# A change to a kernel

A Trainium2 kernel in raw Bass. Each change is traced through the code before it is run; then its result is given, and at the end why.

## The inputs

From the reference program:

~~~python
kernel_name = 'mk_macaron_d4_jaxref_r8_7e680e'
~~~

The reference program's inputs, by name, type and shape:

~~~text
L0_attn_x: float32 [4, 1024, 128]
L0_attn_Wq: float32 [128, 128]
L0_attn_Wk: float32 [128, 128]
L0_attn_Wv: float32 [128, 128]
L0_attn_Wfc: float32 [128, 128]
L0_ffn_router_w: float32 [8, 128]
L0_ffn_w1: float32 [8, 512, 128]
L0_ffn_b1: float32 [8, 512]
L0_ffn_w2: float32 [8, 128, 512]
L0_ffn_b2: float32 [8, 128]
L1_attn_w_qkv: float32 [128, 384]
L1_attn_w_out: float32 [128, 128]
L1_attn_b_out: float32 [128]
L1_ffn_w_gate: int32 [384, 128]
L1_ffn_w_up: int32 [384, 128]
L1_ffn_w_down: int32 [128, 384]
L2_attn_Wq: float32 [128, 128]
L2_attn_bq: float32 [128]
L2_attn_Wk: float32 [128, 128]
L2_attn_bk: float32 [128]
L2_attn_Wv: float32 [128, 128]
L2_attn_bv: float32 [128]
L2_attn_gamma: float32 []
L2_ffn_router_w: float32 [128, 8]
L2_ffn_router_b: float32 [8]
L2_ffn_w1: float32 [8, 128, 512]
L2_ffn_b1: float32 [8, 512]
L2_ffn_w2: float32 [8, 512, 128]
L2_ffn_b2: float32 [8, 128]
L3_attn_time_maa_x: float32 [128]
L3_attn_time_maa_w: float32 [128]
L3_attn_time_maa_k: float32 [128]
L3_attn_time_maa_v: float32 [128]
L3_attn_time_maa_r: float32 [128]
L3_attn_time_maa_g: float32 [128]
L3_attn_time_maa_w1: float32 [128, 160]
L3_attn_time_maa_w2: float32 [5, 32, 128]
L3_attn_time_decay: float32 [128]
L3_attn_time_decay_w1: float32 [128, 64]
L3_attn_time_decay_w2: float32 [64, 128]
L3_attn_time_faaaa: float32 [16, 8]
L3_attn_W_r: float32 [128, 128]
L3_attn_W_k: float32 [128, 128]
L3_attn_W_v: float32 [128, 128]
L3_attn_W_g: float32 [128, 128]
L3_attn_W_o: float32 [128, 128]
L3_attn_ln_gamma: float32 [128]
L3_attn_ln_beta: float32 [128]
L3_ffn_W_r: float32 [128, 128]
L3_ffn_W_k: float32 [128, 128]
L3_ffn_W_v: float32 [128, 128]
L3_ffn_mu_r: float32 [128]
L3_ffn_mu_k: float32 [128]
~~~

## The kernel

This version passes the check below. Parts that the changes do not touch are left out, as marked.

~~~python
from contextlib import ExitStack
import numpy as np
import concourse.bass as bass
import concourse.mybir as mybir
F32 = mybir.dt.float32
BF16 = mybir.dt.bfloat16
I32 = mybir.dt.int32
U32 = mybir.dt.uint32
ALU = mybir.AluOpType
ACT = mybir.ActivationFunctionType
AX = mybir.AxisListType
P = 128
B, S, D = 4, 1024, 128
T = B * S
CH = 512
# ... lines 16 to 92 left out
    n.banks = st.enter_context(nc.psum_tensor("bank", [P, 8, 512], F32))
    n.bank = [n.banks[:, i, :] for i in range(8)]
# ... lines 95 to 109 left out
class Norm:
    def __init__(self, nc, st, net, tag, dest, route, across=False, settled=False, joint=False, deep=False):
# ... lines 112 to 116 left out
        self.nc, self.net, self.dest, self.route = nc, net, dest, route
# ... lines 118 to 158 left out
    def view(self, t, c, width=D):
        if self.across:
            return t[:].rearrange("p (b n d) -> p b n d", b=B, d=width)[:, :, bass.ds(c, 1), :].rearrange(
# ... lines 162 to 167 left out
    def tile_at(self, c, i):
        return i * (NTT // B) + c if self.across else c * TPC + i
    def view3(self, t, c):
        if self.across:
            return t.rearrange("p (b n) r -> p b n r", b=B)[:, :, c, :]
# ... lines 173 to 293 left out
        nc, net = self.nc, self.net
# ... lines 295 to 394 left out
        nc, net = self.nc, self.net
# ... lines 396 to 456 left out
def every_sequence(body):
    for b in range(B):
# ... lines 459 to 746 left out
H = 16
HD = D // H
# ... lines 749 to 756 left out
    def __init__(self, nc, st, net, tag, dest, bank, across=False, bufs=3):
        self.nc, self.net, self.BUFS = nc, net, bufs
# ... lines 759 to 1064 left out
def swiglu_stage(nc, net, tag, src, dest, router, preload=(), after_experts=False):
# ... lines 1066 to 1245 left out
TPB = S // P
# ... lines 1247 to 1249 left out
NS = 6
KROWS = NS * HD
# ... lines 1252 to 1254 left out
LEAD = 2
# ... lines 1256 to 1259 left out
def slot(t, h, start, rows):
    at = (h // 2 % 2) * GROUP_ROWS + start
    return t[at:at + rows, (h // 4 * 2 + h % 2) % QRING, :]
NLOADS = len(Q_RUNS) + len(K_RUNS)
def load_head(net, sp, q_parts, k_parts, b, h):
    for parts, t, runs in ((q_parts, net.Q, Q_RUNS), (k_parts, net.K, K_RUNS)):
        for at, count, p, step in runs:
            rows = parts[p:p + (count if step else 1), h * HD:(h + 1) * HD, b * S:(b + 1) * S]
            sp.dma_start(slot(t, h, at * HD, count * HD),
                         rows if step else rows.broadcast_to([count, HD, S])).then_inc(net.heads_loaded[h % HRING], 16)
def rope_stage(nc, net, tag, src, q_parts, k_parts):
    with Scope(nc) as st:
# ... lines 1272 to 1288 left out
        def _(sp):
# ... lines 1290 to 1301 left out
            for hf in range(HPB):
                sp.wait_ge(stored[hf], 16 * 2 * NPART * B)
# ... lines 1304 to 1336 left out
        def _(pool):
            nc.gpsimd.memset(net.v1[:], 1.0).then_inc(set_up, 1)
            nc.gpsimd.memset(net.K[:], 1.0)
            nc.gpsimd.memset(net.Q[:], 0.0).then_inc(heads_clear, 1)
# ... lines 1341 to 1362 left out
def attention_stage(nc, net, tag, dest, q_parts, k_parts, router):
    with Scope(nc) as st:
# ... lines 1365 to 1368 left out
        PAIRS = TPB // 2
# ... lines 1370 to 1373 left out
        UNITS = B * H
        MCOLS = MROWS * TPB
# ... lines 1376 to 1378 left out
        nm = part.sb("nm", [P, NMRING, TPB])
        rem = part.sb("m_rem", [P, 2, TPB])
        mcols = part.sb("m_cols", [P, NMRING, MROWS, TPB], BF16)
        ident16 = part.sb("ident16", [P, P], BF16)
        mparts = part.sb("m_parts", [MCOLS, 2, P], BF16)
        rd = part.sb("rden", [P, 2, TPB, HEADS_SUMMED])
        vb = part.sb("vb", [P, H, TPB, VCOL])
        sums = part.sb("sums", [P, CH])
        pv_sel = part.sb("pv_sel", [P, HPB * SUM_COLS])
        o = part.sb("o", [P, 2, TPB, D])
# ... lines 1389 to 1392 left out
        (sel_loaded, v_clear, v_ready, a_ready, a_used, nm_split, split_step, s_ready, s_used, pv_step, sums_kept,
         over_step, y_added) = (part.sem(k) for k in (
             "sel_loaded", "v_clear", "v_ready", "a_ready", "a_used", "nm_split", "split_step", "s_ready", "s_used",
# ... lines 1396 to 1399 left out
        def a_bank(n):
            return net.banks[:, 2 * (n % 2):2 * (n % 2) + 2, :]
# ... lines 1402 to 1416 left out
        def ahead(b, h):
            if h < H:
                return b, h
            return None if is_last(b, B) else (b + 1, h - H)
        def before(b, h):
            if h > 0:
                return b, h - 1
            return None if is_first(b) else (b - 1, H - 1)
        def chunk(b, hf):
            return b * HPB + hf
        def p_at(b, h, kt):
            return ((b * H + h) * TPB + kt) % RING
        a_place, s_place = {}, {("max", 0, 0): 0}
        for v in range(LEAD):
            for qt in range(TPB):
                a_place["row", *divmod(v, H), qt] = len(a_place)
        for u in range(UNITS):
            b, h = divmod(u, H)
            for kt in range(TPB):
                if u + LEAD < UNITS:
                    a_place["row", *divmod(u + LEAD, H), kt] = len(a_place)
                for hf in range(HPB):
                    s_place["score", b, h, kt, hf] = len(s_place)
                if kt == TURN_AT and u + 1 < UNITS:
                    s_place["max", *divmod(u + 1, H)] = len(s_place)
                if kt == GATHER_AT and u > 0 and closes((u - 1) % H):
                    a_place["sums", *divmod(u - 1, H)] = len(a_place)
                if kt == END_AT and b > 0:
                    if h in (0, 1):
                        s_place["o", b - 1, h] = len(s_place)
                    if h in (2, 3):
                        a_place["y", b - 1, h - 2] = len(a_place)
                    if h in (5, 7):
                        s_place["xn", b - 1, h // 7] = len(s_place)
        a_place["sums", B - 1, H - 1] = len(a_place)
        for hf in range(HPB):
            s_place["o", B - 1, hf] = len(s_place)
        for hf in range(HPB):
            a_place["y", B - 1, hf] = len(a_place)
        for hf in range(HPB):
            s_place["xn", B - 1, hf] = len(s_place)
        @block.sync
        def _(sp):
            def rows(b, h):
                sp.wait_ge(s_used, s_place["max", b, h] + 1)
                for n in range(MROWS):
                    dst = slot(net.Q, h, KROWS + n, 1).rearrange("r (a t) -> r a t", t=P)
                    sp.dma_start(dst, mparts[n * TPB:(n + 1) * TPB, h % 2, :]).then_inc(m_rows[h % 2], 16)
            def body(b):
                for h in range(H):
                    rows(b, h)
                    fetched = ahead(b, h + HRING - 1)
                    if fetched:
                        last = before(b, h)
                        if last:
                            sp.wait_ge(s_ready, s_place["score", *last, TPB - 1, HPB - 1] + 1)
                        load_head(net, sp, q_parts, k_parts, *fetched)
            sp.dma_start(pv_sel[:], net.ins["pv_sel"]).then_inc(sel_loaded, 16)
            weights = expert_weights(net, "L2")
            for dst, w in weights:
                sp.dma_start(dst[:], w).then_inc(experts, 16)
            every_sequence(body)
            sp.wait_ge(experts, 16 * len(weights))
            for n in range(HRING):
                sp.wait_ge(loaded[n], 16 * NLOADS * B * H // HRING)
            for n in range(2):
                sp.wait_ge(m_rows[n], 16 * MROWS * B * H // 2)
        @block.tensor
        def _(pe):
            def take_a(n):
                need(pe, a_used, n - 1)
                return a_bank(n)
            def take_s(n):
                need(pe, s_used, n - 2)
                return s_bank(n)
            def big(b, h, qt, hf):
                if qt == 0 and hf == 0:
                    pe.wait_ge(loaded[h % HRING], (b * (H // HRING) + h // HRING + 1) * 16 * NLOADS)
                n = a_place["row", b, h, qt]
                out = take_a(n) if hf == 0 else a_bank(n)
                ins = nc.tensor.matmul(out[:, hf, :], slot(net.Q, h, 0, KROWS)[:, qt * P:(qt + 1) * P],
# ... lines 1498 to 1503 stand in the diff
                pe.wait_ge(nm_split, v + 1)
                nc.tensor.matmul(out[0:MCOLS, 0:P], mcols[:, v % NMRING].rearrange("p n q -> p (n q)"), ident16[:],
                                 start=True, stop=True).then_inc(s_ready, 1)
            def small(b, h, kt, hf):
                if kt == 0 and hf == 0:
                    pe.wait_ge(m_rows[h % 2], (b * (H // 2) + h // 2 + 1) * 16 * MROWS)
                out = take_s(s_place["score", b, h, kt, hf])
                nc.tensor.matmul(out[:], slot(net.K, h, 0, KROWS + MROWS)[:, kt * P:(kt + 1) * P],
                                 slot(net.Q, h, 0, KROWS + MROWS)[:, hf * CH:(hf + 1) * CH],
                                 start=True, stop=True).then_inc(s_ready, 1)
            def pv(row):
                unit, half = divmod(row, TPB)
                pair, half = divmod(half, 2)
                b, h = divmod(unit, H)
                if pair == 0 and half == 0:
                    pe.wait_ge(v_ready, unit + 1)
                    need(pe, sums_kept, closed(unit - 1))
                if half == 0:
                    pe.wait_ge(s_used, s_place["score", b, h, 2 * pair + 1, HPB - 1] + 1)
                cols = slice(half * CH // 2, (half + 1) * CH // 2)
                for odd in range(2):
                    kt = 2 * pair + odd
                    for hf in range(HPB):
                        at = (odd * HPB + hf) * VCOL
                        q = pT[:, p_at(b, h, kt), hf * CH:(hf + 1) * CH]
                        ins = nc.tensor.matmul(pv_bank[at:at + VCOL, cols], vb[:, h, kt, :], q[:, cols],
                                               start=(opens(h) and pair == 0 and half == 0), stop=(closes(h) and pair == PAIRS - 1),
                                               skip_group_check=True)
                if half == 1:
                    ins.then_inc(pv_step, 1)
            def gather(b, h):
                done = closed(b * H + h)
                if done == 1:
                    pe.wait_ge(sel_loaded, 16)
                pe.wait_ge(sums_kept, done)
                out = take_a(a_place["sums", b, h])
                W = HPB * SUM_COLS
                for i in range(TPC):
                    ins = nc.tensor.matmul(out[:, 0, i * W:(i + 1) * W], sums[:, i * P:(i + 1) * P],
                                           pv_sel[:], start=True, stop=True)
                ins.then_inc(a_ready, 1)
            def turn_o(b, hf):
                out = take_s(s_place["o", b, hf])
                pe.wait_ge(a_used, a_place["sums", b, H - 1] + 1)
                for i in range(TPC):
                    ins = nc.tensor.transpose(out[:, i * P:(i + 1) * P], o[:, b % 2, i * HPB + hf, :], net.ident[:])
                ins.then_inc(s_ready, 1)
            def project(b, hf):
                out = take_a(a_place["y", b, hf])
                pe.wait_ge(s_used, s_place["o", b, hf] + 1)
                for i in range(TPC):
                    t = slice(hf * CH + i * P, hf * CH + (i + 1) * P)
                    ins = nc.tensor.matmul(out[:, 0, i * P:(i + 1) * P], oT[:, t], net.L1_wout[:], start=True, stop=True)
                ins.then_inc(a_ready, 1)
            def turn_norm(b, hf):
                out = take_s(s_place["xn", b, hf])
                pe.wait_ge(norm.xn_ready, chunk(b, hf) + 1)
                rows = norm.turned_rows(chunk(b, hf))
                for i in range(TPC):
                    ins = nc.tensor.transpose(out[:, i * P:(i + 1) * P], rows[:, i, :], net.ident[:])
                ins.then_inc(s_ready, 1)
            def end_of_sequence(b, h):
                if h in (0, 1):
                    turn_o(b, h)
                if h in (2, 3):
                    project(b, h - 2)
                if h in (5, 7):
                    turn_norm(b, h // 7)
            def body(b):
                if is_first(b):
                    for h in range(LEAD):
                        for qt in range(TPB):
                            for hf in range(HPB):
                                big(b, h, qt, hf)
                            if h == 1 and qt == 3:
                                turn(b, 0)
                for h in range(H):
                    fetched, last, turned = ahead(b, h + LEAD), before(b, h), ahead(b, h + 1)
                    for kt in range(TPB):
# ... lines 1583 to 1588 stand in the diff
                        if (b * H + h) * TPB + kt >= PV_LAG:
                            pv((b * H + h) * TPB + kt - PV_LAG)
                        if kt == GATHER_AT and last and closes(last[1]):
                            gather(*last)
                        if kt == END_AT and not is_first(b):
                            end_of_sequence(b - 1, h)
            every_sequence(body)
            for row in range(UNITS * TPB - PV_LAG, UNITS * TPB):
                pv(row)
            gather(B - 1, H - 1)
            for h in range(H):
                end_of_sequence(B - 1, h)
        @block.scalar
        def _(act):
            def exp(b, h, kt):
                need(act, pv_step, ((b * H + h) * TPB + kt - RING) // 2 + 1)
                for hf in range(HPB):
                    n = s_place["score", b, h, kt, hf]
                    act.wait_ge(s_ready, n + 1)
                    nc.scalar.activation(pT[:, p_at(b, h, kt), hf * CH:(hf + 1) * CH], s_bank(n), ACT.Exp,
                                         scale=HD ** -0.5).then_inc(s_used, 1)
            def keep_max(b, h):
                n = s_place["max", b, h]
                need(act, m_rows[h % 2], (b * (H // 2) + h // 2) * 16 * MROWS)
                act.wait_ge(s_ready, n + 1)
                nc.scalar.activation(mparts[:, h % 2, :], s_bank(n)[0:MCOLS, 0:P], ACT.Copy).then_inc(s_used, 1)
            def evacuate(b, h):
                done = closed(b * H + h)
                act.wait_ge(pv_step, (b * H + h + 1) * PAIRS)
                if done > 1:
                    u = b * H + h - span(h)[2]
                    act.wait_ge(a_ready, a_place["sums", *divmod(u, H)] + 1)
                nc.scalar.activation(sums[:], pv_bank[:], ACT.Copy).then_inc(sums_kept, 1)
            def keep_o(b, hf):
                n = s_place["o", b, hf]
                if b > 0:
                    act.wait_ge(a_ready, a_place["y", b - 1, hf] + 1)
                act.wait_ge(s_ready, n + 1)
                nc.scalar.activation(oT[:, hf * CH:(hf + 1) * CH], s_bank(n), ACT.Copy).then_inc(s_used, 1)
            def keep_norm(b, hf):
                n = s_place["xn", b, hf]
                act.wait_ge(s_ready, n + 1)
                nc.scalar.activation(norm.view(dest, chunk(b, hf)), s_bank(n).rearrange("p (t d) -> p t d", d=D),
                                     ACT.Copy).then_inc(s_used, 1)
            def spread(b, hf, i):
                c = chunk(b, hf)
                if i == 0:
                    act.wait_ge(norm.shift_ready, c + 1)
                    if c > 0:
                        act.wait_ge(s_ready, s_place["xn", *divmod(c - 1, HPB)] + 1)
                rows, x = norm.turned_rows(c), norm.view(net.x, c)
                ins = nc.scalar.activation(rows[:, i, :], x[:, i, :], ACT.Identity, bias=norm.small(norm.shifts, c)[:, i:i + 1],
                                           scale=norm.rstd_at(c)[:, i:i + 1])
                if i == TPC - 1:
                    ins.then_inc(norm.xn_ready, 1)
            def end_of_sequence(b, h, kt):
                if kt == END_AT and h in (0, 1):
                    keep_o(b, h)
                if kt >= 4 and h in (4, 6):
                    spread(b, h // 6, kt - 4)
                if kt == END_AT and h in (5, 7):
                    keep_norm(b, h // 7)
            def body(b):
                if is_first(b):
                    keep_max(b, 0)
                for h in range(H):
                    last, turned = before(b, h), ahead(b, h + 1)
                    for kt in range(TPB):
                        exp(b, h, kt)
                        if kt == TURN_AT and turned:
                            keep_max(*turned)
                        if kt == PV_LAG - 1 and last and closes(last[1]):
                            evacuate(*last)
                        if not is_first(b):
                            end_of_sequence(b - 1, h, kt)
            every_sequence(body)
            evacuate(B - 1, H - 1)
            for h in range(H):
                for kt in range(TPB):
                    end_of_sequence(B - 1, h, kt)
        @block.gpsimd
        def _(pool):
            def split_max(b, h):
# ... lines 1672 to 1676 left out
                pool.wait_ge(a_used, a_place["row", b, h, TPB - 1] + 1)
# ... lines 1678 to 1684 left out
            def copy_v(b, h):
                need(pool, pv_step, ((b - 1) * H + h + 1) * PAIRS)
                nc.gpsimd.tensor_copy(vb[:, h, :, span(h)[1] * V1:(span(h)[1] + 1) * V1],
                                      net.v1[:, bass.ds(b * TPB, TPB), h * (HD + 1):(h + 1) * (HD + 1)]).then_inc(v_ready, 1)
# ... lines 1689 to 1693 left out
            def add_bias(b, hf):
# ... lines 1695 to 1697 left out
                pool.wait_ge(a_used, a_place["y", b, hf] + 1)
                nc.gpsimd.tensor_tensor(x3, x3, b_out, ALU.add).then_inc(norm.x_whole, 1)
            def body(b):
                if is_first(b):
# ... lines 1702 to 1704 left out
                    for h in range(LEAD):
                        copy_v(b, h)
                    split_max(b, 0)
                    for h in range(LEAD, AHEAD):
                        copy_v(b, h)
                    for h in range(1, LEAD - 1):
                        split_max(b, h)
                for h in range(H):
                    done, copied = ahead(b, h + LEAD - 1), ahead(b, h + AHEAD)
# ... lines 1714 to 1720 left out
            for h in range(H):
                end_of_sequence(B - 1, h)
        @block.vector
        def _(dve):
            def largest(b, h, qt):
                v, n = b * H + h, a_place["row", b, h, qt]
# ... lines 1727 to 1729 left out
                nc.vector.tensor_reduce(nm[:, v % NMRING, qt:qt + 1], a_bank(n).rearrange("p a t -> p (a t)"), AX.X, ALU.max,
                                        negate=True).then_inc(a_used, 1)
            def over(b, h):
                g, at, size = span(h)
                n = a_place["sums", b, h]
# ... lines 1735 to 1738 left out
                pv = a_bank(n)[:, 0, 0:TPC * HPB * SUM_COLS].rearrange(
# ... lines 1740 to 1744 left out
                nc.vector.tensor_tensor(o[:, b % 2, :, first:first + size * HD].rearrange("p t (s d) -> p t s d", d=HD),
                                        pv[:, :, :, 0:HD],
                                        bcast(rden.rearrange("p t (s a) -> p t s a", a=1), [P, TPB, size, HD]),
                                        ALU.mult).then_inc(a_used, 1)
            def end_of_sequence(b, h, qt):
                if qt == END_AT and h in (2, 3):
                    c, n = chunk(b, h - 2), a_place["y", b, h - 2]
                    x = net.x[:, bass.ds(c * CH, CH)]
                    dve.wait_ge(a_ready, n + 1)
                    nc.vector.tensor_tensor(x, x, a_bank(n)[:, 0, :], ALU.add).then_inc(a_used, 1)
# ... lines 1755 to 1760 left out
            def body(b):
                if is_first(b):
                    for h in range(LEAD):
                        for qt in range(TPB):
                            largest(b, h, qt)
                for h in range(H):
                    fetched, last = ahead(b, h + LEAD), before(b, h)
                    for qt in range(TPB):
# ... lines 1769 to 1775 left out
            over(B - 1, H - 1)
            for h in range(H):
                for qt in range(TPB):
                    end_of_sequence(B - 1, h, qt)
# ... lines 1780 to 1784 left out
        self.nc, self.net = nc, net
# ... lines 1786 to 1816 left out
def decay_stage(nc, net, tag, src, dest, router):
    with Scope(nc) as st:
# ... lines 1819 to 1822 left out
        qT, kT, qd, kd = (part.sb(k, [P, 2, B, P]) for k in ("qT", "kT", "qd", "kd"))
        kb, aT = part.sb("kb", [P, B, D]), part.sb("aT", [P, B, P])
        v1, state = part.sb("v1", [P, 2, B, W1]), part.sb("state", [P, 2, B, W1])
        den, rden, y = part.sb("den", [P, B]), part.sb("rden", [P, B]), part.sb("y", [P, B, D])
# ... lines 1827 to 1841 left out
        def _(pe):
# ... lines 1843 to 1847 left out
            def rows(n):
                need(pe, kv_biased, n)
                need(pe, carried, 2 * n)
                for b in range(B):
# ... lines 1852 to 1854 left out
            def scores(n):
                pe.wait_ge(qk_kept, 2 * (n + 1))
                need(pe, divided, 2 * n)
                for b in range(B):
# ... lines 1859 to 1861 left out
            def update(n):
                pe.wait_ge(weighted, n + 1)
                for b in range(B):
# ... lines 1865 to 1867 left out
            def sums(n):
# ... lines 1869 to 1871 left out
                for b in range(B):
# ... lines 1873 to 1882 left out
            for n in range(NCH):
                sums(n)
# ... lines 1885 to 1933 left out
        def _(dve):
            def weight(n):
# ... lines 1936 to 1947 left out
                nc.vector.tensor_tensor(qd[:, n % 2], qT[:, n % 2], bcast(q_power.rearrange("p (a t) -> p a t", a=1), [P, B, P]),
# ... lines 1949 to 1951 left out
            def decay(n):
                dve.wait_ge(a_ready, n + 1)
                nc.vector.tensor_tensor(aT[:], num_bank[0][:].rearrange("p (b t) -> p b t", b=B),
                                        bcast(w_decay.rearrange("p (a t) -> p a t", a=1), [P, B, P]),
# ... lines 1956 to 1963 left out
            def divide(n):
# ... lines 1965 to 1967 left out
                for m in range(2):
                    sums = num_bank[m][:, 0:2 * W1].rearrange("p (b e) -> p b e", b=2)
                    ins = nc.vector.tensor_scalar(den[:, 2 * m:2 * m + 2], sums[:, :, D], DEN_EPS, None, ALU.add)
# ... lines 1971 to 1974 left out
                for m in range(2):
                    sums = num_bank[m][:, 0:2 * W1].rearrange("p (b e) -> p b e", b=2)
                    steps.then(nc.vector.tensor_tensor(
                        pair(y, m), sums[:, :, 0:D],
# ... lines 1979 to 2009 left out
def rwkv_ffn_stage(nc, net, tag, src, dest, weights, out=None):
# ... lines 2011 to 2156 left out
NMIX = 5
# ... lines 2158 to 2162 left out
        self.net = net
# ... lines 2164 to 2180 left out
def time_mix_stage(nc, net, tag, src, dest, weights):
    with Scope(nc) as st:
        norm = Norm(nc, st, net, tag, dest, False)
        part = Part(nc, st, tag)
        W, K, V, R, G = range(NMIX)
# ... lines 2186 to 2193 left out
        S_t = part.sb("S", [P, HD, CH + 1])
# ... lines 2195 to 2213 left out
        MIX_BANK = {W: g_bank, K: k_bank, V: v_bank, R: r_bank, G: g_bank}
# ... lines 2215 to 2220 left out
        def _(pe):
# ... lines 2222 to 2228 left out
            def mix(c, f):
                pe.wait_ge(m_kept, 2 * c + (1 if f in (W, K) else 2))
# ... lines 2231 to 2282 left out
            for f in (W, K, V):
                mix(0, f)
            for c in range(NCH):
# ... lines 2286 to 2290 left out
                linear(c, "k", K, k_bank, k_ready)
# ... lines 2292 to 2300 left out
                for j in range(HD):
# ... lines 2302 to 2312 left out
                    if j == 4 and c + 1 < NCH:
                        mix(c + 1, W)
                        mix(c + 1, K)
# ... lines 2316 to 2406 left out
        def _(dve):
# ... lines 2408 to 2474 left out
            for c in range(NCH):
# ... lines 2476 to 2479 left out
                mix(c, K)
# ... lines 2481 to 2506 left out
def rotary_attention(nc, net, tag, src, dest, router):
    with Scope(nc) as st:
        part = Part(nc, st, tag)
        q_parts, k_parts = (nc.dram_tensor(f"{tag}_{w}_parts", [NPART, P, T], BF16, kind="Internal").ap() for w in "qk")
        net.heads_loaded = [part.sem(f"heads_loaded{n}") for n in range(HRING)]
        net.v1 = part.sb("v1", [P, T // P, H * (HD + 1)])
        net.Q, net.K = part.sb("Q", [P, QRING, S], BF16), part.sb("K", [P, QRING, S], BF16)
# ... lines 2514 to 2516 left out
    net.cos, net.sin = (st.enter_context(nc.sbuf_tensor(k, [P, S], F32)) for k in ("cos", "sin"))
# ... lines 2518 to 2520 left out
        net = open_net(nc, st, ins)
# ... lines 2522 to 2524 left out
        net.w1 = experts.enter_context(nc.sbuf_tensor("w1", [P, E, FF], F32))
        net.bs = experts.enter_context(nc.sbuf_tensor("bs", [P, E, BCOLS], F32))
        net.w2 = experts.enter_context(nc.sbuf_tensor("w2", [P, E, FC, D], F32))
# ... lines 2528 to 2627 left out
def kernel(**inputs):
# ... lines 2629 to 2638 left out
    return r.results[0]["out_x"].reshape(B, S, D)
~~~

## The check

Each version is built for the chip and then run in the instruction-level simulator with its race detector on. The run must end, and the outputs must be finite and agree with the reference within bounds. A version can fail by a data race, a semaphore race, a deadlock, NaN or inf, wrong values, a read of memory that it has not written, or a refusal by the build. The simulator fills memory that was never written with NaN and refuses most reads of bytes that still belong to an earlier tile.

## Change 1, to the kernel above

~~~diff
--- before.py
+++ after.py
@@ -1498,6 +1498,12 @@
                                        slot(net.K, h, 0, KROWS)[:, hf * CH:(hf + 1) * CH], start=True, stop=True)
                 if hf == HPB - 1:
                     ins.then_inc(a_ready, 1)
+            def keep_busy(h, kt, hf):
+                if h == H - LEAD and kt == 0 and hf == 0:
+                    pe.wait_ge(a_used, a_place["row", B - 1, H - 1, TPB - 1] + 1)
+                other = H - LEAD + (h + 1) % LEAD
+                nc.tensor.matmul(a_bank(a_place["sums", B - 1, H - LEAD - 1] + 1)[:, hf, :], slot(net.Q, other, 0, KROWS)[:, kt * P:(kt + 1) * P],
+                                 slot(net.K, other, 0, KROWS)[:, hf * CH:(hf + 1) * CH], start=True, stop=True)
             def turn(b, h):
                 v = b * H + h
                 out = take_s(s_place["max", b, h])
@@ -1583,6 +1589,8 @@
                         for hf in range(HPB):
                             if fetched:
                                 big(*fetched, kt, hf)
+                            else:
+                                keep_busy(h, kt, hf)
                             small(b, h, kt, hf)
                         if kt == TURN_AT and turned:
                             turn(*turned)
~~~

### Trace

1. The diff, in order.
 - Hunk 1 adds `keep_busy(h, kt, hf)` on TensorE. It has one guarded wait on `a_used`, then a matmul into half `hf` of an A bank pair, reading `net.Q` and `net.K` rows 0 to KROWS of head `other`. It increments nothing.
 - Hunk 2 adds an `else` to `if fetched`, which calls `keep_busy` before `small`.

2. Trips. `fetched = ahead(b, h + LEAD)` is None only when `h + 2 >= 16` in the last sequence, so b=3 with h=14 and h=15. Each has 8 kt times 2 hf, or 32 added matmuls over the two heads. At h=0 and h=13 of b=3, and throughout b=0, `big` runs as before.

3. Which bank is written? In the place loop, u=61 (3,13) appends the last row, `("row",3,15,7)`; call it r. At u=62, h=14, no row is added. The "y" places need h 2 or 3. So `("sums",3,13)`, if present, is r+1, and `keep_busy` writes `a_bank(r+2)`, the same pair as place r. The gather of (3,13) uses the other pair.

4. Does the key exist? It needs `closes(13)`. The definitions of `closes`, `span` and `HEADS_SUMMED` are left out. Four blocks of `VCOL` rows must fit 128 partitions, so VCOL is at most 32, and a head takes HD+1=9 columns: at most 3 heads per group. Groups of 2, or 3,3,3,3,2,2, close at 13; 3,3,3,3,3,1 would not, and the lookup would raise while building. The printed lines do not decide between these, so this remains a residual risk.

5. Is the pair free at the first write? At h=14, kt=0, hf=0 PE waits `a_used >= r+1`. All printed `a_used` increments are on VectorE, one per place: `largest`, `over`, and the y add. The value r+1 therefore means the reduction of place r has completed, along with everything before it. The remaining 31 matmuls follow on the same PE queue.

6. Who uses the pair next? If 13 closes under those groupings, 14 does not, and the next place is `("sums",3,15)` = r+2, gathered after the loop. That gather first waits `sums_kept`, whose evacuation waits `pv_step` for all 64 units. The last pv matmul is issued after the last `keep_busy`, and matmuls complete in program order as the Trainium skill's TensorE page says. The junk is finished before the gather. This also orders the 48-row matmuls before the 128-row gather in one bank.

7. Would a reader see junk? `over(3,15)` reads columns that the gather wrote with `start=True`. `project` places r+3 and r+4 use `take_a` and overwrite 512 columns. VectorE's `over(3,13)` reads pair r+1, which is a different bank pair.

8. Can the new wait hang? Place r's `big` is issued at h=13, kt=7. Its `largest` needs that `a_ready` and whatever hidden ring wait protects `nm`; the split of an older head belongs to earlier trips. `turn(3,15)` at h=14 already waits `nm_split` for unit 63, and that split waits the same `a_used` value r+1. The new wait only moves this demand from TURN_AT to kt=0. What lies between is smalls of head 14 and lagged pv rows; the printed VectorE branches need neither for place r. Lines 1769 to 1775 are left out.

9. Are the operands written and stable? For h=14, `other` = 14 + 15%2 = 15; for h=15, `other` = 14. PE already waited `loaded[...]` for both heads in `big(3,14)` and `big(3,15)` at qt=0. The later `m_rows` DMAs of head 15 land in rows KROWS and up, while the added reads stop at KROWS. No head is loaded past 15, because `fetched` on sync is None, so slot 14 stays whole during h=15. No overlap with a writer remains.

10. Legality: 48 by 128 stationary and 48 by 512 moving, bf16, both starting at the same partition, with one fp32 bank out. This matches `big` exactly. Accumulation bits are cleared only in banks of pair r+2, where no group is open; pv accumulates in `pv_bank` and scores in `s_bank`.

11. Weighing: the riskiest new access is the write into the pair of place r, closed by `pe.wait_ge(a_used, ... + 1)` before it and by `pe.wait_ge(sums_kept, done)` after it. The open point is the `("sums",3,13)` key. The choice of 13 fits the exact parity needed, so a pass is the forecast.

Verdict before the run: it passes the check (chance of passing: 87 in 100).

### Result

The version passed the check.

## Why change 1 passed

A near version failed with a data race:

~~~text
PsumBankConflict: PSUM bank conflict (core 0): DVE READ(bank) and the earlier PE WRITE(bank) both use PSUM bank 0, partitions 0-31, and nothing orders them: the earlier instruction is PE instruction #6663 and engine DVE is only synchronized with PE instructions through #6654.
Prior Instruction I-25540 :  PE Matmult out=[dt.float32@bank_set:[[4096, 128], [1, 512]]] in=[dt.bfloat16@attn1_K_set+265216:[[4096, 48], [1, 512]], dt.bfloat16@attn1_Q_set+265984:[[4096, 48], [1, 128]]] start_tensor_calc=True stop_tensor_calc=True tile_size=(64, 128) tile_position=(64, 0) 
[cut]
~~~

From that version to this one:

~~~diff
--- before.py
+++ after.py
@@ -1503,5 +1503,5 @@
                     pe.wait_ge(a_used, a_place["row", B - 1, H - 1, TPB - 1] + 1)
                 other = H - LEAD + (h + 1) % LEAD
-                nc.tensor.matmul(a_bank(kt)[:, hf, :], slot(net.Q, other, 0, KROWS)[:, kt * P:(kt + 1) * P],
+                nc.tensor.matmul(a_bank(a_place["sums", B - 1, H - LEAD - 1] + 1)[:, hf, :], slot(net.Q, other, 0, KROWS)[:, kt * P:(kt + 1) * P],
                                  slot(net.K, other, 0, KROWS)[:, hf * CH:(hf + 1) * CH], start=True, stop=True)
             def turn(b, h):
~~~

The dangerous place is the bank pair that the added matmuls overwrite. `a_bank(n)` picks one of two pairs by parity. The last row place, call it r, is `("row", 3, 15, 7)`, and `("sums", 3, 13)` is r+1. So `a_place["sums", B - 1, H - LEAD - 1] + 1` gives r+2, the pair of place r.

PE first waits `a_used >= r+1`, so VectorE has finished reducing place r. The next user, the gather of (3,15), comes after the loop and waits `sums_kept`, which follows the last `pv_step`.

The near version used `a_bank(kt)`. That alternates between both pairs and so also wrote the pair of r+1, where `gather(3, 13)` leaves sums for `over(3, 13)`. No added matmul waits for that read, because the one added wait covers only r.

The message shows the hazard on bank 0: a DVE read, synchronized with PE only through #6654, against an added matmul, #6663. Its 48-row K and Q operands fit both `keep_busy` and `big`; the version that passed has the same `big` calls, so the added matmul is the one meant. The DVE instruction is not named; it is likely the read in `over(3, 13)`.

The rule comes from the message and from the Trainium skill's PSUM page: two engines on one bank and quadrant need an ordering. On a chip this version was not run.

The trace in hindsight. The forecast was right. Step 3 decided it, with steps 5 to 7: the target is the pair of place r, not the pair holding the sums of (3,13). 

Recounted: h=14 and 15, 8 kt, 2 hf give 32 matmuls, and the wait value is r+1. The result settles step 4's doubt: the build found the key `("sums", 3, 13)`, so 13 closes a group. Step 6 assumed that 14 does not close one; the clean run agrees with it.

Step 8 rested partly on the left-out VectorE and Pool lines, and the run ended without a deadlock. Step 11's "fits the exact parity needed" was a guess about the key. The near version's message supports the parity reading.

To carry over. When filler matmuls are added to a two-pair PSUM ring, find which place each pair holds during those trips and check that the one added wait covers the last reader of every pair written. A bank index taken from a loop counter can reach the pair that another engine is still reading.
